# A change to a kernel

A Trainium2 kernel in raw Bass. Each change is traced through the code before it is run; then its result is given, and at the end why.

## The inputs

From the reference program:

~~~python
kernel_name = 'mk_perceiver_d1_seqx_r4_9c2898'
~~~

The reference program's inputs, by name, type and shape:

~~~text
x: float32 [16, 64, 1024]
ctx_4096: float32 [16, 1024, 1024]
L0_xattn_x1_scale: float32 [1]
L0_xattn_x1_zp: float32 [1]
L0_xattn_x2_scale: float32 [1]
L0_xattn_x2_zp: float32 [1]
L0_attn_Wqkv: float32 [1024, 1088]
L0_attn_Wo: float32 [1024, 1024]
L0_ffn_weight: float32 [1024, 1024]
L0_ffn_bias: float32 [1024]
L0_ffn_gate_w: float32 [8, 1024]
L0_ffn_in_channel_scale: float32 [8, 1024]
L0_ffn_out_channel_scale: float32 [8, 1024]
~~~

## The kernel

This version passes the check below. Parts that the changes do not touch are left out, as marked.

~~~python
from contextlib import ExitStack
import numpy as np
import concourse.bass as bass
from concourse import mybir
F32 = mybir.dt.float32
F16 = mybir.dt.float16
BF16 = mybir.dt.bfloat16
FP8 = mybir.dt.float8e4
I16 = mybir.dt.int16
I32 = mybir.dt.int32
ALU = mybir.AluOpType
ACT = mybir.ActivationFunctionType
AX = mybir.AxisListType
P = 128
B, S, H = 16, 64, 1024
TILES = B * S // P
NH, D = 32, 32
NQKV = NH * D + 2 * D
KT = H // P
E = 8
HALF = 512
EPS = 1e-5
NEG_INF = -1e30
SCALE = float(D) ** -0.5
C_W, C_LN, C_ATT, C_XS = 256.0, 1024.0, 16.0, 16.0
ITEMS = 8
RING = 4
UNITS = 66
def alibi_table():
    base = 2.0 ** (-2.0 ** (-(np.log2(NH) - 3)))
    slopes = (base ** np.arange(1, NH + 1, dtype=np.float64)).astype(np.float32)
    pos = np.arange(S, dtype=np.float32)
# ... lines 33 to 36 left out
class Step:
    T_ORDER = [("M", "PT00"), ("M", "PT01"), ("M", "PT10"), ("M", "PT11"), ("M", "Ta0"), ("M", "Ta1"),
               ("F", "T10"), ("F", "T11"), ("M", "T20"), ("M", "T21"), ("F", "Tk"), ("M", "rl"),
               ("F", "Tq0"), ("N", "T0"), ("F", "Tq1"), ("M", "rT"), ("M", "is0"), ("M", "is1")]
    def __init__(self, i, j, offset, used):
        self.i, self.j, self.offset, self.used = i, j, offset, used
        fixed = isinstance(i, int)
        self.next = not fixed or i + 1 < TILES
        self.front = not fixed or 0 <= i < TILES
        self.middle = not fixed or 1 <= i <= TILES
        self.back = not fixed or i >= 2
        has = {"N": self.next, "F": self.front, "M": self.middle}
        self.names = [n for r, n in self.T_ORDER if has[r]]
    def parity(self, ahead=0):
# ... lines 51 to 58 stand in the diff
        return (self.used[0] + self.names.index(name)) // 2 + self.used[1]
    def last_bank(self, back):
# ... lines 61 to 63 left out
def plain_step(i):
    n = 0
    for k in range(-1, i):
        has = {"N": k + 1 < TILES, "F": 0 <= k < TILES, "M": 1 <= k <= TILES}
        n += sum(has[r] for r, _ in Step.T_ORDER)
    return Step(i, 0, i, (n, 0))
def loop_step(j, offset):
    first, per = plain_step(1).used[0], len(Step.T_ORDER) // 2
    return Step(j * 2 + offset, j, offset, (first, (j * 2 + (offset - 1)) * per))
class Chain:
    def __init__(self, e, sem, per_round):
        self.e, self.sem, self.per_round = e, sem, per_round
        self.n, self.rounds = 0, 0
    def link(self, ins):
        ins.then_inc(self.sem, 1)
        self.n += 1
        self.e.wait_ge(self.sem, self.rounds + self.n)
def run_steps(e, first_half, second_half, chain=None):
    second_half(plain_step(-1))
    first_half(plain_step(0))
    second_half(plain_step(0))
    first_half(plain_step(1))
    rounds = (TILES - 2) // 2
    start = chain.n if chain else 0
    with e.Fori(0, rounds) as j:
        if chain:
            chain.rounds = j * chain.per_round
        for u in range(2):
            second_half(loop_step(j, 1 + u))
            first_half(loop_step(j, 2 + u))
        if chain:
            assert chain.n - start == chain.per_round, chain.n - start
    if chain:
        chain.n, chain.rounds = start + rounds * chain.per_round, 0
    for i in range(TILES - 1, TILES + 2):
        second_half(plain_step(i))
        if i < TILES + 1:
# ... lines 101 to 104 left out
def build(nc, x, context, s1_in, z1_in, s2_in, z2_in, wqkv, wo, w_t, bias, gate_t, in_scale,
          out_scale, alibi, part_mask, out):
    ctx = ExitStack()
    with ctx:
        def sb(name, shape, dt):
            return ctx.enter_context(nc.sbuf_tensor(name, shape, dt))
        def sem(name):
            return ctx.enter_context(nc.semaphore(name))
# ... lines 113 to 115 left out
        alibi_sb = sb("alibi_sb", [P, NH // 2 * S], F32)
        bias_sb = sb("bias_sb", [P, H], F32)
        gate_sb = sb("gate_sb", [P, KT, E], F32)
        insc = sb("insc", [4 * E, H], F16)
        outsc = sb("outsc", [4 * E, H], F16)
# ... lines 121 to 123 left out
        mask_sb = sb("mask_sb", [4 * E, 2], F32)
# ... lines 125 to 128 left out
        (qS1, qZ1, qS2, qZ2) = (quant[:, k:k + 1] for k in range(4))
        qpar = sb("qpar", [P, 10], F32)
        (qR1, qR2, qZi, qF, qZ2s, qS12, qC, qKf, qT1, qT2) = (qpar[:, k:k + 1] for k in range(10))
# ... lines 132 to 135 left out
        X = [sb(f"X{k}", [P, H], F32) for k in range(2)]
        X2 = sb("X2", [P, H], F32)
# ... lines 138 to 142 left out
        ln2T = sb("ln2T", [P, KT, P], F32)
        attT = [sb(f"attT_{p}", [P, KT, P], F16) for p in ("hi", "lo")]
# ... lines 145 to 148 left out
        Pr = sb("Pr", [P, 2, NH // 2 * S], F32)
        PT = [sb(f"PT_{p}", [P, 2, HALF], F16) for p in ("hi", "lo")]
        tok = sb("tok", [P, H], F32)
# ... lines 152 to 158 left out
        rs = sb("rs", [P, 4], F32)
        rstack = sb("rstack", [P, 4, E], F16)
        rT = sb("rT", [4 * E, P], F16)
        C = ctx.enter_context(nc.psum_tensor("C", [P, 2, HALF], F32))
        T = ctx.enter_context(nc.psum_tensor("T", [P, 2, HALF], F32))
# ... lines 164 to 169 stand in the diff
        s_out = sem("s_out")
        s_init = sem("s_init")
        s_prep = sem("s_prep")
        s_prepa = sem("s_prepa")
# ... lines 174 to 201 left out
        s_an = sem("s_an")
        s_Ta = sem("s_Ta")
        s_tahi = sem("s_tahi")
# ... lines 205 to 222 left out
        s_free = [sem(f"s_free{k}") for k in range(2)]
# ... lines 224 to 232 left out
        pieces = {0: [("qkv", k) for k in range(KT)],
                  1: [("wo", k) for k in range(KT // 2)] + [("ffn", k) for k in range(KT // 2)]}
        def uses(t, c):
            more = 0 if isinstance(t, int) and t == 0 else 2 if isinstance(t, int) and t == 1 else 4
            return t * 2 + (c // RING + more)
        def subtract_max(e, s, h, b):
            rows = Pr[:, b, h * HALF:(h + 1) * HALF].rearrange("p (g k) -> p g k", k=S)
# ... lines 240 to 245 stand in the diff
            def load_piece(slot, use, dst, src):
                at_least(e, s_rf[slot], use)
                e.dma_start(dst, src).then_inc(s_ld[slot], 16)
            e.dma_start(quant[:, 0:1], s1_in.rearrange("(o c) -> o c", o=1).broadcast_to([P, 1]))\
# ... lines 250 to 252 left out
            e.dma_start(quant[:, 2:3], s2_in.rearrange("(o c) -> o c", o=1).broadcast_to([P, 1]))\
                .then_inc(s_quant, 16)
            e.dma_start(quant[:, 3:4], z2_in.rearrange("(o c) -> o c", o=1).broadcast_to([P, 1]))\
                .then_inc(s_quant, 16)
# ... lines 257 to 276 stand in the diff
                            dst, src = ring[:, slot, 0:NQKV], wqkv_v[:, k, :]
                        else:
# ... lines 279 to 291 stand in the diff
                                     fill=1.0, base=0, pattern=[[-1, P]], channel_multiplier=1))
            for m in (*kbd, *vbd):
                link(e.memset(m[:, :, :], 0.0))
# ... lines 295 to 299 left out
            def inv_std(k, t, factor):
# ... lines 301 to 303 left out
                e.tensor_tensor(rstd[k][:, 2:3], rstd[k][:, 1:2], consts[:, factor:factor + 1],
                                ALU.mult).then_inc(s_rstd[k], 1)
            def first_half(s):
                if s.middle:
                    subtract_max(e, s, 0, 1)
                    subtract_max(e, s, 1, 1)
                for n in range(2):
                    if s.back:
                        cols = slice(n * HALF, (n + 1) * HALF)
                        e.wait_ge(s_fe, (s.i - 2) * 2 + n + 1)
                        if n == 0:
                            e.wait_ge(s_x2b, s.i - 1)
                        e.tensor_tensor(X2[:, cols], X2[:, cols], XL[:, cols], ALU.add).then_inc(s_y, 1)
            def second_half(s):
                if s.front:
# ... lines 319 to 329 stand in the diff
                    e.wait_ge(s_row, s.i + 2)
                    nx = X[s.parity(1)]
                    e.tensor_tensor(nx[:, :], nx[:, :], rowsum[:, 1:2].broadcast_to([P, H]), ALU.add)\
                        .then_inc(s_xc, 1)
            run_steps(e, first_half, second_half, chain)
        @block.scalar
        def _(e):
            def hi_part(dst, src, scale, done):
                e.activation(dst, src, ACT.Identity, scale=scale).then_inc(done, 1)
            def load_x(s):
                at_least(e, s_x2, s.i * 2)
                e.dma_start(X[s.parity(1)][:, :], x_v[bass.ds(s.i + 1, 1)].rearrange("o p h -> (o p) h"))\
                    .then_inc(s_x[s.parity(1)], 16)
            def conv(t, c):
                slot, use = c % RING, uses(t, c)
                e.wait_ge(s_ld[slot], (use + 1) * 16)
# ... lines 346 to 355 stand in the diff
                        dst, src, f, sc = Wqkv[0][:, k, :], ring[:, slot, 0:NQKV], ACT.Identity, C_W
                    else:
                        src = ring[:, slot, :].rearrange("p (k n) -> p k n", k=2)
                        dst = (Wo[0] if kind == "wo" else sgn)[:, 2 * k:2 * k + 2, :]
                        f, sc = (ACT.Identity, C_W) if kind == "wo" else (ACT.Sign, 1.0)
                    if kind == "ffn":
                        e.activation(dst, src, f, scale=sc, saturate=False).then_inc(s_rf[slot], 1)
                    else:
                        e.activation(dst, src, f, scale=sc).then_inc(s_whi, 1)
            def exp(s, h, b):
# ... lines 366 to 368 left out
                e.activation(Pr[:, b, cols], Pr[:, b, cols], ACT.Exp).then_inc(s_exp, 1)
# ... lines 370 to 378 left out
            def store(s):
                t = s.i - 2
                e.wait_ge(s_y, t * 2 + 2)
                e.dma_start(out_v[bass.ds(t, 1)].rearrange("o p h -> (o p) h"), X2[:, :])\
                    .then_inc(s_out, 16)
            def pt_hi(s, h, b):
                n = (s.i - 1) * 4 + 2 * h + b
# ... lines 386 to 397 stand in the diff
                if c == 0:
                    at_least(e, s_ffn, (s.i - 1) * 2)
                hi_part(T16[0][:, 4 * c:4 * c + 4, :].rearrange("p k t -> p (k t)"),
                        T[:, s.bank(f"T1{c}"), :], 1.0, s_t1hi)
# ... lines 402 to 406 left out
            def kv_copy(s):
                e.wait_ge(s_qkv, s.i * 3 + 1)
                at_least(e, s_Tq, s.i * 3)
                e.activation(q_sb[:, H:].rearrange("p (r d) -> p r d", r=4),
                             C[:, 0, 0:D].unsqueeze(1).broadcast_to([P, 4, D]), ACT.Identity,
                             scale=dq).then_inc(s_q, 1)
                at_least(e, s_pv, s.i * 4)
                for b in range(2):
                    for h in range(2):
                        last = e.activation(vbd[0][h * S:(h + 1) * S, b, h * D:(h + 1) * D],
                                            C[b * S:(b + 1) * S, 0, D:2 * D], ACT.Identity, scale=dq)
                last.then_inc(s_vhi, 1)
# ... lines 419 to 437 left out
            def t0_copy(s):
# ... lines 439 to 441 left out
                e.activation(aT[:, :, :].rearrange("p k t -> p (k t)"), T[:, bank, :].bitcast(BF16),
                             ACT.Identity).then_inc(s_free[bank], 1)
            def router_exp(s):
                m = s.i - 1
                e.wait_ge(s_nmx, m + 1)
                e.activation(rt[:, E:2 * E], rt[:, 0:E], ACT.Exp, bias=rs[:, 0:1]).then_inc(s_rexp, 1)
# ... lines 448 to 453 left out
            def xs_hi(s, c):
                m = s.i - 1
                e.wait_ge(s_xs, m * 2 + c + 1)
                if c == 0 and s.front:
                    e.wait_ge(s_qkv, s.i * 3 + 3)
# ... lines 459 to 469 stand in the diff
                    conv(s.i, 6)
                if b:
# ... lines 472 to 479 left out
                if f:
                    conv(s.i, 7)
# ... lines 482 to 516 stand in the diff
                    t2_copy(s, 0)
# ... lines 518 to 524 stand in the diff
                if f:
# ... lines 526 to 538 stand in the diff
            chain = Chain(e, s_dve, 2 * LINKS)
            link = chain.link
            def lo_part(dst, src, hi, scale, done):
                if scale == 1.0:
                    e.tensor_tensor(dst, src, hi, ALU.subtract).then_inc(done, 1)
                else:
# ... lines 545 to 558 stand in the diff
            link(e.tensor_tensor(qT1, qF, zfrac[:, 0, 0:1], ALU.subtract))
# ... lines 560 to 580 stand in the diff
                        hi, lo, src = Wqkv[0][:, k, :], Wqkv[1][:, k, :], ring[:, slot, 0:NQKV]
                    else:
                        hi, lo = (w[:, 2 * k:2 * k + 2, :] for w in Wo)
                        src = ring[:, slot, :].rearrange("p (k n) -> p k n", k=2)
                    lo_part(lo, src, hi, C_W, s_rf[slot])
            def stats(k, src, waits):
# ... lines 587 to 591 left out
            def norm(k, t, src, ins_done):
                e.wait_ge(s_rstd[k], t + 1)
# ... lines 594 to 600 stand in the diff
                else:
# ... lines 602 to 607 stand in the diff
                                accum_out=rowsum[:, 0:1]).then_inc(s_a, 1)
                e.wait_ge(s_a, t + 1)
                e.tensor_scalar(rowsum[:, 1:2], rowsum[:, 0:1], qKf, qC, ALU.add, ALU.mult)\
                    .then_inc(s_row, 1)
            def stats0(s):
                e.wait_ge(s_x[s.parity(1)], (s.pair(1) + 1) * 16)
                stats(0, X[s.parity(1)], lambda h: None)
            def clip(t, c):
                slot = c % RING
                e.wait_ge(s_rf[slot], uses(t, c) + 1)
                at_least(e, s_ctx, t * 4 + c // 2 - 1)
                e.tensor_scalar(b16[:, slot, :, :].rearrange("p k n -> p (k n)"), i16[:, c % 2, :],
                                -128.0, 127.0, ALU.max, ALU.min).then_inc(s_clip, 1)
            def x1(s):
                src = X[s.parity()]
                e.wait_ge(s_ctx, s.i * 4 + 4)
                e.wait_ge(s_xc, s.i + 1)
                e.scalar_tensor_tensor(src[:, :], C[:, :, :].rearrange("p a n -> p (a n)"), qS12,
                                       src[:, :], ALU.mult, ALU.add).then_inc(s_x1, 1)
# ... lines 627 to 638 left out
            def v_lo(s):
                e.wait_ge(s_vhi, s.i + 1)
                for b in range(2):
                    for h in range(2):
                        at = (slice(h * S, (h + 1) * S), b, slice(h * D, (h + 1) * D))
                        last = e.scalar_tensor_tensor(vbd[1][at], C[b * S:(b + 1) * S, 0, D:2 * D],
                                                      1.0 / (C_W * C_LN), vbd[0][at],
                                                      ALU.mult, ALU.subtract)
                last.then_inc(s_v, 1)
            def q_lo(s, c):
                e.wait_ge(s_qhi, s.i * 3 + (c + 1) % 3 + 1)
                if c < 2:
                    bank = s.bank(f"Tq{c}")
                    hi, lo = (t[:, :, 4 * c:4 * c + 4, :].rearrange("p b g t -> p g b t") for t in qT)
                    lo_part(lo, T[:, bank, :].rearrange("p (g b t) -> p g b t", b=2, t=S), hi, 1.0,
                            s_free[bank])
                else:
                    bank = s.bank("Tk")
                    for j in range(4):
                        at = (slice(32 * j, 32 * j + 32), slice(None), slice(S * j, S * j + S))
                        last = e.tensor_tensor(kbd[1][at], T[32 * j:32 * j + 32, bank, 0:P]
                                               .rearrange("p (b k) -> p b k", b=2), kbd[0][at],
                                               ALU.subtract)
# ... lines 662 to 667 stand in the diff
                                       ALU.mult, ALU.add).then_inc(s_stt, 1)
            def row_max(s, h, b):
                e.wait_ge(s_stt, (s.i - 1) * 4 + 2 * h + b + 1)
                e.tensor_reduce(mx[:, b, 8 * h:8 * h + 8], Pr[:, b, h * HALF:(h + 1) * HALF]
                                .rearrange("p (g k) -> p g k", k=S), AX.X, ALU.max).then_inc(s_mx, 1)
            def pt_lo(s, h, b):
                bank = s.bank(f"PT{h}{b}")
                e.wait_ge(s_pthi, (s.i - 1) * 4 + 2 * h + b + 1)
                lo_part(PT[1][:, b, :], T[:, bank, :], PT[0][:, b, :], 1.0, s_free[bank])
            def attn_rows(s, h, b):
                n = (s.i - 1) * 4 + 2 * h + b
                e.wait_ge(s_pv, n + 1)
                at_least(e, s_an, n)
                u = R[:, 2 * b + h, 0:4 * UNITS].rearrange("p (u w) -> p u w", w=UNITS)
                link(e.reciprocal(rcp[:, :, :], u[:, :, 2 * D:UNITS]))
                o = tok[:, (2 * b + h) * 256:(2 * b + h + 1) * 256]
                e.tensor_tensor(o.rearrange("p (u h d) -> p u h d", u=4, h=2),
# ... lines 685 to 696 stand in the diff
                e.wait_ge(s_wo, m * 2 + n + 1)
                at_least(e, s_out, m * 16)
                cols = slice(n * HALF, (n + 1) * HALF)
                e.scalar_tensor_tensor(X2[:, cols], R[:, n, :], 1.0 / (C_W * C_ATT), src[:, cols],
                                       ALU.mult, ALU.add).then_inc(s_x2, 1)
            def stats2(s):
                stats(2, X2, lambda h: e.wait_ge(s_x2, (s.i - 1) * 2 + h + 1))
            def norm2(s):
# ... lines 705 to 709 left out
                norm(2, m, X2, lambda ins: ins.then_inc(s_xl2, 1))
            def router_max(s):
                m, bank = s.i - 1, s.bank("rl")
                e.wait_ge(s_rl, m + 1)
                e.tensor_copy(rt[:, 0:E], T[:, bank, 0:E]).then_inc(s_free[bank], 1)
                e.wait_ge(s_free[bank], s.turn("rl") + 1)
                e.tensor_reduce(rs[:, 0:1], rt[:, 0:E], AX.X, ALU.max, negate=True).then_inc(s_nmx, 1)
# ... lines 717 to 737 left out
            def result(s, n):
# ... lines 739 to 742 left out
                e.scalar_tensor_tensor(XL[:, cols], R[:, 2 + n, :], 1.0 / C_XS, XL[:, cols],
                                       ALU.mult, ALU.mult).then_inc(s_fe, 1)
            def first_half(s):
                f, m, b = s.front, s.middle, s.back
                if m:
                    row_max(s, 0, 0)
                    subtract_max(e, s, 0, 0)
# ... lines 750 to 848 stand in the diff
                return bank
            def emptied(s, name):
                e.wait_ge(s_free[s.bank(name)], s.turn(name) + 1)
# ... lines 852 to 855 left out
            def t0(s):
# ... lines 857 to 859 left out
                for k in range(KT):
                    last = e.transpose(T[:, bank, :].bitcast(BF16)[:, k * P:(k + 1) * P],
                                       rows[:, k, :], ident_b[:, :])
                last.then_inc(s_T0, 1)
            def context(t, pair, s=None):
# ... lines 865 to 869 left out
                def products(k, lhs, first, last):
                    for n in range(2):
                        for b in range(2):
                            ins = e.matmul(C[b * S:(b + 1) * S, n, :], lhs(b),
# ... lines 874 to 884 left out
            def transposes(s, name, blocks, done):
                bank = bank_for(s, name)
                for n, src in enumerate(blocks):
                    last = e.transpose(T[:, bank, n * P:(n + 1) * P], src, ident[:, :])
                last.then_inc(done, 1)
            def t1(s):
                e.wait_ge(s_xl1, s.i + 1)
                for c in range(2):
# ... lines 893 to 913 stand in the diff
                if c < 2:
# ... lines 915 to 918 left out
            def scores(s, h, b):
# ... lines 920 to 925 left out
                for half in range(2):
                    pair = 2 * h + half
                    lhs = [t[:, b, 2 * pair:2 * pair + 2, :].rearrange("p g t -> p (g t)") for t in qT]
                    last = split_product(R[:, 2 * b + h, half * 256:(half + 1) * 256],
                                         lhs, [k[:, b, :] for k in kbd], True, True)
                last.then_inc(s_sc, 1)
# ... lines 932 to 939 left out
            def pv(s, h, b):
# ... lines 941 to 950 left out
                for n in range(4):
                    dst = R[:, 2 * b + h, n * UNITS:(n + 1) * UNITS]
# ... lines 953 to 970 stand in the diff
                if k == KT - 1:
                    last.then_inc(s_wo, 1)
# ... lines 973 to 978 left out
            def router(s):
# ... lines 980 to 982 left out
                for k in range(KT):
                    last = e.matmul(T[:, bank, 0:E], ln2T[:, k, :], gate_sb[:, k, :],
                                    start=k == 0, stop=k == KT - 1)
                last.then_inc(s_rl, 1)
# ... lines 987 to 992 left out
            def inscale(s, c):
                bank = bank_for(s, f"is{c}")
# ... lines 995 to 1001 stand in the diff
                                    start=True, stop=True)
                last.then_inc(s_is, 1)
            def outscale(s, n):
                bank = s.last_bank(1 - n)
                e.wait_ge(s_free[bank], s.turns_before(bank))
                if s.middle:
                    e.wait_ge(s_stt, (s.i - 1) * 4 + 2 + n)
                elif n == 0:
                    e.wait_ge(s_x2, TILES * 2)
                ins = e.matmul(R[:, n, :], rT[:, :], outsc[:, n * HALF:(n + 1) * HALF],
                               start=True, stop=True)
                if n == 1:
                    ins.then_inc(s_os, 1)
            def ffn(s, n, ks):
                for k in ks:
                    for part in range(2):
                        last = e.matmul(R[:, 2 + n, :], T16[part][:, k, :],
                                        sgn[:, k, n * HALF:(n + 1) * HALF],
# ... lines 1020 to 1026 stand in the diff
                    outscale(s, 0)
                    ffn(s, 0, low)
# ... lines 1029 to 1038 left out
                    pt(s, 1, 0)
                    pt(s, 1, 1)
# ... lines 1041 to 1080 stand in the diff
                if f:
                    tq(s, 1)
# ... lines 1083 to 1107 left out
    high = (np.arange(4 * E) // E % 2 == 0).astype(np.float32)
# ... lines 1109 to 1117 left out
~~~

## The check

Each version is built for the chip and then run in the instruction-level simulator with its race detector on. The run must end, and the outputs must be finite and agree with the reference within bounds. A version can fail by a data race, a semaphore race, a deadlock, NaN or inf, wrong values, a read of memory that it has not written, or a refusal by the build. The simulator fills memory that was never written with NaN and refuses most reads of bytes that still belong to an earlier tile.

## Change 1, to the kernel above

~~~diff
--- before.py
+++ after.py
@@ -51,8 +51,8 @@
         return (self.offset + ahead) % 2
     def pair(self, ahead=0):
         return self.j + (self.offset + ahead) // 2
-    def is_step(self, i):
-        return isinstance(self.i, int) and self.i == i
+    def is_step(self, *steps):
+        return isinstance(self.i, int) and self.i in steps
     def bank(self, name):
         return (self.used[0] + self.names.index(name)) % 2
     def turn(self, name):
@@ -164,6 +164,8 @@
         R = ctx.enter_context(nc.psum_tensor("R", [P, 4, HALF], F32))
         s_quant = sem("s_quant")
         s_const = sem("s_const")
+        s_bias = sem("s_bias")
+        s_warm = sem("s_warm")
         s_ld = [sem(f"s_ld{k}") for k in range(RING)]
         s_rf = [sem(f"s_rf{k}") for k in range(RING)]
         s_x = [sem(f"s_x{k}") for k in range(2)]
@@ -240,6 +242,10 @@
             e.wait_ge(s_mx, (s.i - 1) * 4 + 2 * h + b + 1)
             e.tensor_tensor(rows, rows, mx[:, b, 8 * h:8 * h + 8].unsqueeze(2).broadcast_to([P, 8, S]),
                             ALU.subtract).then_inc(s_sub[b], 1)
+        def attT_half(part, h):
+            return attT[part][:, 4 * h:4 * h + 4, :].rearrange("p g (b t) -> p b g t", b=2)
+        in_raw = X2[0:4 * E, :]
+        out_raw = ln2T[0:4 * E, :, :].rearrange("p k t -> p (k t)")
         block = ctx.enter_context(nc.Block())
         @block.sync
         def _(e):
@@ -257,20 +263,15 @@
             def first_half(s):
                 if not s.front:
                     return
+                if s.is_step(1):
+                    e.dma_start(bias_sb[:, :], bias.rearrange("(o n) -> o n", o=1)
+                                .broadcast_to([P, H])).then_inc(s_bias, 16)
                 for c in range(ITEMS):
                     pair, b = divmod(c, 2)
                     src = ctx_v[bass.ds(s.i * 2 + b, 1), :, pair * 2 * H:(pair + 1) * 2 * H]
                     load_piece(c % RING, uses(s.i, c), ring[:, c % RING, :],
                                src.rearrange("o p n -> (o p) n"))
-                if s.is_step(0):
-                    for dst, src in ((alibi_sb[:, :], alibi), (mask_sb[:, :], part_mask),
-                                     (bias_sb[:, :], bias.rearrange("(o n) -> o n", o=1).broadcast_to([P, H])),
-                                     (gate_sb[:, :, :], gate_t.rearrange("(k p) e -> p k e", p=P))):
-                        e.dma_start(dst, src).then_inc(s_const, 16)
-                    for k in range(4):
-                        e.dma_start(Pr[k * E:(k + 1) * E, 0, :], in_scale).then_inc(s_const, 16)
-                        e.dma_start(Pr[k * E:(k + 1) * E, 1, :], out_scale).then_inc(s_const, 16)
-                if any(s.is_step(i) for i in pieces):
+                if s.is_step(*pieces):
                     for n, (kind, k) in enumerate(pieces[s.i]):
                         slot = n % RING
                         if kind == "qkv":
@@ -279,13 +280,21 @@
                             dst = ring[:, slot, :].rearrange("p (k n) -> p k n", k=2)
                             src = (wo_v if kind == "wo" else wt_v)[:, 2 * k:2 * k + 2, :]
                         load_piece(slot, uses(s.i, ITEMS - 1) + 1 + n // RING, dst, src)
+                if s.is_step(0):
+                    for dst, src in ((alibi_sb[:, :], alibi), (mask_sb[:, :], part_mask),
+                                     (gate_sb[:, :, :], gate_t.rearrange("(k p) e -> p k e", p=P))):
+                        e.dma_start(dst, src).then_inc(s_const, 16)
+                    for dst, src in ((in_raw, in_scale), (out_raw, out_scale)):
+                        for k in range(4):
+                            e.dma_start(dst[k * E:(k + 1) * E, :], src).then_inc(s_const, 16)
             run_steps(e, first_half, lambda s: None)
             e.wait_ge(s_out, 16 * TILES)
-        ALL_CONST = 16 * (4 + 8)
+        ALL_CONST = 16 * (3 + 8)
         @block.gpsimd
         def _(e):
             chain = Chain(e, s_pool, 12)
             link = chain.link
+            e.memset(rs[:, 3:4], 0.0).then_inc(s_warm, 1)
             for m in (ident, ident_b, ident_h):
                 link(e.memset(m[:, :], 0.0))
                 link(e.affine_select(out=m[:, :], in_=m[:, :], compare_op=ALU.not_equal,
@@ -319,11 +328,11 @@
                     inv_std(1, s.i, 3)
                 if s.middle:
                     inv_std(2, s.i - 1, 2)
-                    if s.is_step(1):
-                        e.wait_ge(s_const, ALL_CONST)
                 if s.next:
                     inv_std(0, s.i + 1, 2)
                 if s.middle:
+                    if s.is_step(1):
+                        e.wait_ge(s_bias, 16)
                     e.wait_ge(s_xl2, s.i)
                     e.tensor_tensor(X2[:, :], X2[:, :], bias_sb[:, :], ALU.add).then_inc(s_x2b, 1)
                 if s.next:
@@ -346,10 +355,10 @@
                 at_least(e, s_clip, t * ITEMS + c - 1)
                 e.activation(i16[:, c % 2, :], ring[:, slot, :], ACT.Identity, scale=qR2,
                              bias=qZ2s).then_inc(s_rf[slot], 1)
-            def weights(s, wanted):
+            def weights(s, wanted, first=0, count=KT):
                 for n, (kind, k) in enumerate(pieces[s.i]):
                     slot = n % RING
-                    if kind != wanted:
+                    if kind != wanted or not first <= k < first + count:
                         continue
                     e.wait_ge(s_ld[slot], (uses(s.i, ITEMS - 1) + 2 + n // RING) * 16)
                     if kind == "qkv":
@@ -386,12 +395,12 @@
                 e.wait_ge(s_PT, n + 1)
                 at_least(e, s_pv, n - 1)
                 hi_part(PT[0][:, b, :], T[:, s.bank(f"PT{h}{b}"), :], 1.0, s_pthi)
-            def ta_hi(s, b):
+            def ta_hi(s, h):
                 m = s.i - 1
-                e.wait_ge(s_Ta, m * 2 + b + 1)
+                e.wait_ge(s_Ta, m * 2 + h + 1)
                 at_least(e, s_wo, m * 2)
-                e.activation(attT[0][:, :, b * S:(b + 1) * S],
-                             T[:, s.bank(f"Ta{b}"), :].rearrange("p (g t) -> p g t", t=S),
+                e.activation(attT_half(0, h), T[:, s.bank(f"Ta{h}"), :]
+                             .rearrange("p (b g t) -> p b g t", b=2, t=S),
                              ACT.Identity, scale=C_ATT).then_inc(s_tahi, 1)
             def t1_hi(s, c):
                 e.wait_ge(s_T1, s.i * 2 + c + 1)
@@ -459,11 +468,14 @@
                 if c == 0 and not s.front:
                     e.wait_ge(s_ffn, m * 2)
                 hi_part(T16[0][:, 4 * c:4 * c + 4, :], ln2T[:, 4 * c:4 * c + 4, :], 1.0, s_xshi)
-            e.wait_ge(s_prep, 1)
             def prepare_scales():
                 e.wait_ge(s_const, ALL_CONST)
-                e.activation(insc[:, :], Pr[0:4 * E, 0, :], ACT.Identity).then_inc(s_prepa, 1)
-                e.activation(outsc[:, :], Pr[0:4 * E, 1, :], ACT.Identity).then_inc(s_prepa, 1)
+                e.activation(insc[:, :], in_raw, ACT.Identity).then_inc(s_prepa, 1)
+                e.activation(outsc[:, :], out_raw, ACT.Identity).then_inc(s_prepa, 1)
+            e.wait_ge(s_warm, 1)
+            e.activation(rs[:, 2:3], rs[:, 3:4], ACT.Identity)
+            load_x(plain_step(-1))
+            e.wait_ge(s_prep, 1)
             def first_half(s):
                 f, m, b = s.front, s.middle, s.back
                 if f:
@@ -482,35 +494,42 @@
                 if m:
                     pt_hi(s, 1, 0)
                     pt_hi(s, 1, 1)
-                if s.is_step(0):
-                    prepare_scales()
-                    weights(s, "qkv")
+                if m:
+                    ta_hi(s, 0)
                 if s.is_step(1):
-                    weights(s, "wo")
-                if m:
-                    ta_hi(s, 0)
+                    weights(s, "wo", 0, 2)
+                if m:
                     ta_hi(s, 1)
+                if s.is_step(1):
+                    weights(s, "wo", 2, 2)
                 if b:
                     store(s)
+            def second_half(s):
+                f, m, n = s.front, s.middle, s.next
+                late = s.is_step(0, 1)
+                early = n and not late
+                if early:
+                    conv(s.i + 1, 0)
+                    conv(s.i + 1, 1)
+                    conv(s.i + 1, 2)
+                if s.is_step(0):
+                    load_x(s)
+                    weights(s, "qkv", 0, KT // 2)
+                if f:
+                    t1_hi(s, 0)
+                    t1_hi(s, 1)
+                if s.is_step(0):
+                    weights(s, "qkv", KT // 2)
+                if f:
+                    kv_copy(s)
+                if n and not s.is_step(-1, 0):
+                    load_x(s)
                 if s.is_step(1):
                     weights(s, "ffn")
-            def second_half(s):
-                f, m, n = s.front, s.middle, s.next
-                if n:
-                    conv(s.i + 1, 0)
-                    conv(s.i + 1, 1)
+                if early:
+                    conv(s.i + 1, 3)
                     if f:
-                        conv(s.i + 1, 2)
-                if f:
-                    t1_hi(s, 0)
-                    t1_hi(s, 1)
-                    kv_copy(s)
-                if n:
-                    load_x(s)
-                    if not f:
-                        conv(s.i + 1, 2)
-                    conv(s.i + 1, 3)
-                    conv(s.i + 1, 4)
+                        conv(s.i + 1, 4)
                 if f:
                     q_copy(s, 0)
                 if m:
@@ -518,7 +537,7 @@
                     t2_copy(s, 1)
                 if f:
                     q_hi(s, 2)
-                if n:
+                if early and f:
                     conv(s.i + 1, 5)
                 if m:
                     router_exp(s)
@@ -526,13 +545,29 @@
                     q_hi(s, 0)
                 if n:
                     t0_copy(s)
+                if s.is_step(-1):
+                    conv(s.i + 1, 4)
+                    conv(s.i + 1, 5)
                 if f:
                     q_copy(s, 1)
+                if late:
+                    conv(s.i + 1, 0)
+                    conv(s.i + 1, 1)
+                if f:
                     q_hi(s, 1)
+                if s.is_step(0):
+                    prepare_scales()
                 if m:
                     rt_copy(s)
+                if late:
+                    conv(s.i + 1, 2)
+                if m:
                     xs_hi(s, 0)
                     xs_hi(s, 1)
+                if late:
+                    conv(s.i + 1, 3)
+                    conv(s.i + 1, 4)
+                    conv(s.i + 1, 5)
             run_steps(e, first_half, second_half)
         @block.vector
         def _(e):
@@ -545,14 +580,15 @@
                     e.scalar_tensor_tensor(dst, src, scale, hi, ALU.mult, ALU.subtract)\
                         .then_inc(done, 1)
             e.wait_ge(s_quant, 4 * 16)
+            link(e.reciprocal(qR2, qS2))
+            link(e.tensor_scalar(qZ2s, qZ2, -128.0, None, ALU.add))
+            e.tensor_tensor(qS12, qS1, qS2, ALU.mult).then_inc(s_prep, 1)
+            e.wait_ge(s_prep, 1)
             link(e.reciprocal(qR1, qS1))
-            link(e.reciprocal(qR2, qS2))
             link(e.tensor_scalar(zi32[:, :], qZ1, 0.0, 255.0, ALU.max, ALU.min))
             link(e.tensor_copy(qZi, zi32[:, :]))
             link(e.tensor_tensor(qF, qZi, qZ1, ALU.subtract))
             link(e.tensor_scalar(zflag[:, :], qF, 0.0, None, ALU.not_equal))
-            link(e.tensor_scalar(qZ2s, qZ2, -128.0, None, ALU.add))
-            link(e.tensor_tensor(qS12, qS1, qS2, ALU.mult))
             link(e.scalar_tensor_tensor(qC, qZ2s, -1.0, qS12, ALU.mult, ALU.mult))
             link(e.tensor_scalar(qKf, qF, float(H), None, ALU.mult))
             link(e.tensor_copy(zfrac[:, 0, :], qF.broadcast_to([P, S])))
@@ -560,21 +596,19 @@
             link(e.tensor_copy(zfrac[:, 1, :], qT1.broadcast_to([P, S])))
             link(e.tensor_tensor(qT2, qT1, zfrac[:, 1, 0:1], ALU.subtract))
             e.tensor_copy(zfrac[:, 2, :], qT2.broadcast_to([P, S])).then_inc(s_prep, 1)
-            e.wait_ge(s_prep, 1)
+            e.wait_ge(s_prep, 2)
             def prepare_scales():
-                for k, sc in enumerate((insc, outsc)):
+                for k, (raw, sc) in enumerate(((in_raw, insc), (out_raw, outsc))):
                     e.wait_ge(s_prepa, k + 1)
-                    link(e.tensor_tensor(Pr[0:4 * E, k, :], Pr[0:4 * E, k, :], sc[:, :], ALU.subtract))
-                    link(e.tensor_scalar(Pr[0:4 * E, k, :], Pr[0:4 * E, k, :], mask_sb[:, 1:2], None,
-                                         ALU.mult))
-                    ins = e.scalar_tensor_tensor(sc[:, :], sc[:, :], mask_sb[:, 0:1],
-                                                 Pr[0:4 * E, k, :], ALU.mult, ALU.add)
+                    link(e.tensor_tensor(raw, raw, sc[:, :], ALU.subtract))
+                    link(e.tensor_scalar(raw, raw, mask_sb[:, 1:2], None, ALU.mult))
+                    ins = e.scalar_tensor_tensor(sc[:, :], sc[:, :], mask_sb[:, 0:1], raw,
+                                                 ALU.mult, ALU.add)
                     ins.then_inc(s_prep, 1)
-                e.wait_ge(s_prep, 3)
-            def weights(s):
+            def weights(s, first=0, count=KT):
                 for n, (kind, k) in enumerate(pieces[s.i]):
                     slot = n % RING
-                    if kind == "ffn":
+                    if kind == "ffn" or not first <= k < first + count:
                         continue
                     e.wait_ge(s_whi, {0: 0, 1: KT}[s.i] + n + 1)
                     if kind == "qkv":
@@ -594,7 +628,7 @@
                 ins = e.tensor_scalar(XL[:, :], src[:, :], mv[k][:, 0:1], rstd[k][:, 2:3],
                                       ALU.subtract, ALU.mult)
                 ins_done(ins)
-            def norm0(s):
+            def norm0(s, between=lambda: None):
                 src, t = X[s.parity(1)], s.i + 1
                 if s.middle:
                     e.wait_ge(s_T2, s.i * 2)
@@ -602,6 +636,7 @@
                     at_least(e, s_T1, s.i * 2 + 2)
                 norm(0, t, src, link)
                 link(e.tensor_scalar(aq[:, :], XL[:, :], qR1, qZ1, ALU.mult, ALU.add))
+                between()
                 link(e.tensor_scalar(aq[:, :], aq[:, :], 0.0, 255.0, ALU.max, ALU.min))
                 at_least(e, s_T0, t)
                 e.tensor_scalar(a16[:, :], aq[:, :], qZi, None, ALU.subtract, ALU.add,
@@ -662,6 +697,8 @@
                     last.then_inc(s_free[bank], 1)
             def scores_in(t, h, b):
                 e.wait_ge(s_sc, t * 4 + 2 * h + b + 1)
+                if isinstance(t, int) and t == 0:
+                    e.wait_ge(s_const, ALL_CONST)
                 at_least(e, s_PT, t * 4)
                 cols = slice(h * HALF, (h + 1) * HALF)
                 e.scalar_tensor_tensor(Pr[:, b, cols], R[:, 2 * b + h, :], SCALE, alibi_sb[:, cols],
@@ -685,12 +722,15 @@
                                 u[:, :, 0:2 * D].rearrange("p u (h d) -> p u h d", h=2),
                                 rcp[:, :, :].unsqueeze(3).broadcast_to([P, 4, 2, D]),
                                 ALU.mult).then_inc(s_an, 1)
-            def ta_lo(s, b):
-                bank = s.bank(f"Ta{b}")
-                e.wait_ge(s_tahi, (s.i - 1) * 2 + b + 1)
-                lo_part(attT[1][:, :, b * S:(b + 1) * S],
-                        T[:, bank, :].rearrange("p (g t) -> p g t", t=S),
-                        attT[0][:, :, b * S:(b + 1) * S], C_ATT, s_free[bank])
+            def ta_lo(s, h):
+                bank = s.bank(f"Ta{h}")
+                e.wait_ge(s_tahi, (s.i - 1) * 2 + h + 1)
+                for b in range(2):
+                    last = e.scalar_tensor_tensor(
+                        attT_half(1, h)[:, b, :, :],
+                        T[:, bank, b * 256:(b + 1) * 256].rearrange("p (g t) -> p g t", t=S),
+                        C_ATT, attT_half(0, h)[:, b, :, :], ALU.mult, ALU.subtract)
+                last.then_inc(s_free[bank], 1)
             def x2(s, n):
                 m = s.i - 1
                 src = X[s.parity(-1)]
@@ -750,99 +790,117 @@
                     row_max(s, 0, 1)
                     scores_in(s.i - 1, 1, 1)
                     row_max(s, 1, 0)
+                    pt_lo(s, 0, 0)
+                    pt_lo(s, 0, 1)
                     subtract_max(e, s, 1, 0)
                     row_max(s, 1, 1)
-                if f:
-                    clip(s.i, 5)
-                if m:
-                    pt_lo(s, 0, 0)
-                    pt_lo(s, 0, 1)
                 if b:
                     result(s, 0)
                 if m:
                     attn_rows(s, 0, 0)
                     attn_rows(s, 0, 1)
                 if f:
-                    clip(s.i, 6)
+                    clip(s.i, 5)
                 if m:
                     pt_lo(s, 1, 0)
                     pt_lo(s, 1, 1)
+                    ta_lo(s, 0)
                 if b:
                     result(s, 1)
+                if f:
+                    clip(s.i, 6)
+                    clip(s.i, 7)
                 if m:
                     attn_rows(s, 1, 0)
-                if s.is_step(0):
-                    clip(s.i, 7)
-                    prepare_scales()
-                    weights(s)
-                if s.is_step(1):
                     attn_rows(s, 1, 1)
-                    clip(s.i, 7)
-                    weights(s)
-                    ta_lo(s, 0)
-                    ta_lo(s, 1)
-                elif m:
-                    ta_lo(s, 0)
-                    attn_rows(s, 1, 1)
-                    if f:
-                        clip(s.i, 7)
-                    ta_lo(s, 1)
             def second_half(s):
                 f, m, n = s.front, s.middle, s.next
-                if n:
+                late = s.is_step(0, 1)
+                early = n and not late
+                if s.is_step(-1):
+                    stats0(s)
+                    norm0(s)
+                if early:
                     clip(s.i + 1, 0)
                 if f:
                     x1(s)
-                if n:
+                if s.is_step(1):
+                    weights(s, 0, 2)
+                if m:
+                    ta_lo(s, 1)
+                if s.is_step(0):
+                    weights(s, 0, 2)
+                if early:
                     clip(s.i + 1, 1)
                 if f:
                     norm1(s)
+                if s.is_step(0):
+                    weights(s, 2, 2)
+                if s.is_step(1):
+                    weights(s, 2, 2)
                 if m:
                     x2(s, 0)
                 if f:
                     t1_lo(s, 0)
                     t1_lo(s, 1)
+                if s.is_step(0):
+                    weights(s, 4, 4)
                 if m:
                     x2(s, 1)
                     stats2(s)
                 if f:
                     v_lo(s)
-                if n:
+                if early:
                     clip(s.i + 1, 2)
                 if m:
                     norm2(s)
-                if n:
+                if n and not s.is_step(-1):
                     stats0(s)
+                if early:
                     clip(s.i + 1, 3)
-                if n:
-                    norm0(s)
-                if f:
+                if n and not s.is_step(-1):
+                    norm0(s, lambda: q_lo(s, 2))
+                elif f:
                     q_lo(s, 2)
                 if m:
                     router_max(s)
                     router_probs(s)
                 if f:
                     q_lo(s, 0)
-                if n:
+                if late:
+                    clip(s.i + 1, 0)
+                    clip(s.i + 1, 1)
+                if early:
                     clip(s.i + 1, 4)
                 if f:
                     q_lo(s, 1)
                     scores_in(s.i, 0, 0)
                     scores_in(s.i, 0, 1)
+                if s.is_step(0):
+                    prepare_scales()
+                if late:
+                    clip(s.i + 1, 2)
                 if m:
                     xs(s, 0)
                     xs(s, 1)
                     xs_lo(s, 0)
                     xs_lo(s, 1)
+                if late:
+                    clip(s.i + 1, 3)
                 if f:
                     scores_in(s.i, 1, 0)
+                if late:
+                    clip(s.i + 1, 4)
             run_steps(e, first_half, second_half, chain)
         @block.tensor
         def _(e):
             e.wait_ge(s_init, 1)
-            e.wait_ge(s_prep, 1)
+            e.wait_ge(s_prep, 2)
             uneven = e.alloc_register("uneven")
             e.reg_load(uneven, zflag[0:1, 0:1])
+            low, high = range(KT // 2), range(KT // 2, KT)
+            def k_low(ks):
+                return ks[0] == 0
             def bank_for(s, name):
                 bank = s.bank(name)
                 at_least(e, s_free[bank], s.turn(name))
@@ -893,21 +951,20 @@
                     transposes(s, f"T1{c}", [XL[:, k * P:(k + 1) * P] for k in range(4 * c, 4 * c + 4)],
                                s_T1)
             def qkv(s, n, ks=range(KT)):
-                if n == 2:
+                if n == 2 and k_low(ks):
                     emptied(s, "T10")
                     emptied(s, "T11")
                     e.wait_ge(s_x1, s.i + 1)
-                    if s.is_step(0):
-                        for slot in range(RING):
-                            e.wait_ge(s_rf[slot], 4)
-                if n == 0:
+                if n == 0 and k_low(ks):
                     at_least(e, s_an, s.i * 4)
                 dst = (R[:, 2, :], R[:, 3, :], C[:, 0, 0:2 * D])[n]
                 cols = slice(n * HALF, min((n + 1) * HALF, NQKV))
                 for k in ks:
+                    if s.is_step(0) and n == 2:
+                        e.wait_ge(s_rf[k % RING], 3 + k // RING)
                     last = split_product(dst, [t[:, k, :] for t in T16], [w[:, k, cols] for w in Wqkv],
                                          k == 0, k == KT - 1)
-                if k == KT - 1:
+                if ks[-1] == KT - 1:
                     last.then_inc(s_qkv, 1)
             def tq(s, c):
                 e.wait_ge(s_q, s.i * 3 + (c + 1) % 3 + 1)
@@ -953,18 +1010,20 @@
                     lhs = [p[:, b, n * P:(n + 1) * P] for p in PT]
                     last = split_product(dst, lhs, [v[:, b, :] for v in vbd], True, True)
                 last.then_inc(s_pv, 1)
-            def ta(s, b):
-                e.wait_ge(s_an, (s.i - 1) * 4 + b + 3)
-                transposes(s, f"Ta{b}", [tok[:, b * HALF + n * P:b * HALF + (n + 1) * P]
-                                         for n in range(4)], s_Ta)
-            def project(s, n, ks=range(KT)):
-                if n == 0:
+            def ta(s, h):
+                e.wait_ge(s_an, (s.i - 1) * 4 + 2 * h + 2)
+                transposes(s, f"Ta{h}", [tok[:, b * HALF + n * P:b * HALF + (n + 1) * P]
+                                         for b in range(2) for n in (2 * h, 2 * h + 1)], s_Ta)
+            def project(s, n, ks):
+                if k_low(ks) and n == 0:
                     emptied(s, "Ta0")
+                if k_low(ks) and n == 1:
+                    e.wait_ge(s_an, (s.i - 1) * 4 + 3)
+                if not k_low(ks) and n == 0:
                     emptied(s, "Ta1")
-                    if s.is_step(1):
-                        for slot in range(RING):
-                            e.wait_ge(s_rf[slot], 7)
                 for k in ks:
+                    if s.is_step(1) and n == 0:
+                        e.wait_ge(s_rf[k // 2], 7)
                     last = split_product(R[:, n, :], [t[:, k, :] for t in attT],
                                          [w[:, k, n * HALF:(n + 1) * HALF] for w in Wo],
                                          k == 0, k == KT - 1)
@@ -995,7 +1054,7 @@
                 if c == 0:
                     emptied(s, "rT")
                     if s.is_step(1):
-                        e.wait_ge(s_prep, 3)
+                        e.wait_ge(s_prep, 4)
                 for k in range(4):
                     at = (4 * c + k) * P
                     last = e.matmul(T[:, bank, k * P:(k + 1) * P], insc[:, at:at + P], rT[:, :],
@@ -1020,7 +1079,6 @@
                                         start=k == 0 and part == 0, stop=k == KT - 1 and part == 1)
                 if k == KT - 1:
                     last.then_inc(s_ffn, 1)
-            low, high = range(KT // 2), range(KT // 2, KT)
             def first_half(s):
                 f, m, b = s.front, s.middle, s.back
                 if b:
@@ -1041,40 +1099,49 @@
                 if b:
                     ffn(s, 1, high)
                 if m:
+                    ta(s, 0)
                     pv(s, 1, 0)
-                    ta(s, 0)
+                if f:
+                    context(s.i, 2)
+                if m:
                     pv(s, 1, 1)
                 if f:
-                    context(s.i, 2)
-                if m:
+                    context(s.i, 3)
+                if m:
+                    project(s, 0, low)
                     ta(s, 1)
-                if f:
-                    context(s.i, 3)
-                if m:
-                    project(s, 0)
                     project(s, 1, low)
+                    project(s, 0, high)
             def second_half(s):
                 f, m, n = s.front, s.middle, s.next
                 if f:
                     t1(s)
                 if m:
                     project(s, 1, high)
-                if f:
+                if s.is_step(0):
+                    for k in range(KT):
+                        for c in (2, 0, 1):
+                            qkv(s, c, [k])
+                elif f:
                     qkv(s, 2)
                     qkv(s, 0)
                 if m:
                     t2(s)
                 if f:
-                    qkv(s, 1, low)
+                    if not s.is_step(0):
+                        qkv(s, 1, low[:1])
                     tq(s, 2)
+                    if not s.is_step(0):
+                        qkv(s, 1, low[1:])
                 if m:
                     router(s)
                 if f:
                     tq(s, 0)
+                if f and not s.is_step(0):
                     qkv(s, 1, high[:1])
                 if n:
                     t0(s)
-                if f:
+                if f and not s.is_step(0):
                     qkv(s, 1, high[1:])
                 if n:
                     context(s.i + 1, 0, s)
~~~

### Trace

1. Hunks in order.
- `is_step(*steps)`: several steps allowed.
- New `s_bias`, `s_warm`.
- `attT_half`; `in_raw` = X2 rows 0-31, `out_raw` = ln2T rows 0-31.
- sync: bias load moves to step 1 on `s_bias`; weight pieces precede the constants; scales go to the raw views; `ALL_CONST` = 176.
- gpsimd: memset of `rs[:, 3:4]`; waits on `s_bias`.
- scalar: `weights` ranges, `ta_hi` by h, `prepare_scales` moved, a dummy activation, early `load_x`, reordered `conv`.
- vector: shorter path to `s_prep` 1, later `s_prep` numbers, `between` in `norm0`, `ta_lo` by h, reordered `clip`/`pt_lo`/`weights`.
- tensor: per-k waits in `qkv` and `project`, `ta` by h, interleaved step 0, reordered projections.

2. `s_prep` counts. Increments: qS12 gives 1, the last zfrac copy gives 2, `prepare_scales` gives 3 and 4. Scalar waits 1 and uses qR2 and qZ2s, both linked before qS12. Vector and tensor wait 2, which covers zflag. `inscale` waits 4, so both scale tables are complete. All increments are on vector, in one order. qC reads qS12 after `e.wait_ge(s_prep, 1)`. Numbers agree.

3. Constants. Three plus eight DMAs of 16 make 176. Does every reader still wait? alibi: `scores_in` at t = 0 waits `ALL_CONST`. Mask and raw scales: scalar waits `ALL_CONST`, vector waits `s_prepa`. Gate: `router` first runs in step 1, on ln2T which scalar copies after its own `ALL_CONST` wait in step 0, so the order is carried. bias: gpsimd waits `s_bias` 16 before its only printed reader.

4. Can the later constants deadlock? Sync in step 0 loads qkv n = 0-3 at use 2 (needs conv 4-7, done by the end of the first half) and n = 4-7 at use 3 (needs vector `weights` for k = 0-3). Vector runs those after `x1` and around `norm1`, before any `scores_in` or `prepare_scales`. Neither needs a constant from that list. No cycle.

5. Reuse of X2 and ln2T as raw buffers. Their DMAs run in step 0; `x2` first writes X2 in step 1, on vector after `prepare_scales`. ln2T is next written by scalar `t2_copy` in step 1, which waits on a transpose of `norm2`'s result, a vector instruction after the last read of `out_raw`. The Trainium skill states that VectorE's queue is strict FIFO. The dropped wait `s_prep, 3` guarded no later vector read of insc or outsc; tensor waits 4.

6. `s_rf` arithmetic. uses(0,7) = 1, so qkv pieces are uses 2 and 3; waits of `3 + k // RING` give 3 for k < 4, 4 beyond. uses(1,7) = 5, so wo is use 6 and the wait is 7 with slot `k // 2`, two k per piece. ffn is use 7, tile 2 begins at 8. Correct.

7. Step -1. Scalar: conv 0, 1, 2, 3, then `t0_copy`, conv 4, 5. Vector: `stats0`, `norm0`, clips 0-4. conv 2 needs `s_clip` 1, which follows `norm0`; `norm0` needs X[0], whose load scalar issued before `s_prep`. clip 4 needs `s_ctx` 1, from context(0,0), which needs clips 0 and 1 and the T0 copy. conv 5 needs `s_clip` 4, clip 3. All progress.

8. Step 0 second half. Scalar: load_x, weights 0-3, t1_hi, weights 4-7, kv_copy. Vector: x1, weights 0-3 around norm1, t1_lo, weights 4-7. Scalar's weights 4-7 wait for loads released by vector's weights 0-3; t1_lo waits only for t1_hi, ahead of them. Tensor's `for c in (2, 0, 1)` at k = 7 increments `s_qkv` as 1, 2, 3 in the order expected. The three groups sit in banks C0, R2, R3, so no start flag clears another group's bits. `k_low([k])` is true only for k = 0, giving the x1 and emptied waits once.

9. Late clips in step 0. context(1,0) needs clips 0 and 1 of tile 1, and tq(1) follows it. Scalar issues conv 0 and 1 before q_hi(1); vector issues those clips before q_lo(1). No circle. conv 2 needs clip 0; conv 5 needs `s_clip` four past the tile, clip 3, issued before `scores_in(1,0)`. In step 1 conv 2 follows rt_copy, whose router inputs precede clip 2 on vector; xs follows clip 2 and conv 3 follows xs_hi.

10. `between` in `norm0`: q_lo(2) waits for q_hi(2). Scalar before q_hi(2) has conv 3 and 4 (needing clips up to 2, ahead of norm0) and t2_copy (needing norm2, also ahead). tq(2) needs kv_copy and a bank released by T20's copy. a16 and T0 come afterwards, and t0 follows tq(2) on tensor. Closed, with an intact chain count because q_lo adds no link.

11. First half of a middle step, say i = 3. Tensor: ta(0), pv(1,0), context 2, pv(1,1), context 3, project(0, low), ta(1), project(1, low), project(0, high). ta(0) waits `s_an` 10, the rows (0,0) and (0,1), before vector's pt_lo(1,·); its bank needs PT10 freed, by pt_lo(1,0). clip 5 comes before pt_lo(1,·), and conv 7 needs `s_clip` t*8+6, clip 5. clips 6 and 7 follow ta_lo(0), which needs only ta(0) and ta_hi(0). context 3 then goes. attn_rows(1,1) gives `s_an` 12 for ta(1).

12. R banks: project(0) overwrites R0 after `s_an` 10; project(1) waits `(i-1)*4 + 3` = 11, the rows (1,0) in R1. qkv(0) waits `s_an` 12 before R2, and R3 follows. Good.

13. pt_lo(0,·) now precedes subtract_max(1,0). Would exp(1,0) on scalar stand before pt_hi(0,0)? That order is in lines left out; printed lines show no cycle.

14. project(0, low) waits slots 0 and 1 at 7: vector weights(0,2) after x1, which needs context 3, already issued. Scalar converts wo 0-1 before ta_hi(1), so ta(1), behind that project, is reachable. project(0, high) needs ta_lo(1) and weights(2,2), neither requiring t1.

15. Layout of attT. Block order b then n in (2h, 2h+1) gives columns (b, g, t), matching `"p (b g t) -> p b g t"`, with g = 4h..4h+3. ta_lo's two instructions take 256 columns each; the last frees the bank. Project low reads k 0-3, half 0 only.

16. Warm-up: the dummy activation reads `rs[:, 3:4]` after `s_warm`. It writes column 2; later router work on vector follows scalar's `s_rexp`.

17. Weighing: no fault found. The riskiest access is `out_raw` in ln2T against t2_copy, closed by norm2's place after prepare_scales on vector. The residual risk is a slot-like cycle in step 13's unseen order. Forecast: it should pass.

Verdict before the run: it passes the check (chance of passing: 80 in 100).

### Result

The version deadlocked.

~~~text
DeadlockException: Deadlock detected!
simulate(): machine quiescent with 33 timeline(s) still parked — deadlock:
  core 0 I-121: parked on SemWait { wait: SyncWait { sync_type: semaphore, id: 108, ant_name: Some("s_rf0"), wait_mode: sem_ge_imm, wait_value: Some(7), wait_reg: None }, receive_overhead_ns: 0 }
  core 0 I-2539: parked on SemWait { wait: SyncWait { sync_type: semaphore, id: 108, ant_name: Some("s_rf0"), wait_mode: sem_ge_imm, wait_value: Some(7), wait_reg: None }, receive_overhead_ns: 29 }
  core 0 I-332: parked on SemWait { wait: SyncWait { sync_type: semaphore, id: 123, ant_name: Some("s_st1"), wait_mode: sem_ge_reg, wait_value: None, wait_reg: Some("Pool_tmp_329") }, receive_overhead_ns: 35 }
  core 0 I-4232: parked on SemWait { wait: SyncWait { sync_type: semaphore, id: 108, ant_name: So
~~~

## Trying a fix

I-121 and I-2539 are parked on s_rf0 for 7; that fits the sync load of ffn piece 0 and the wait in project(0, low). I-332 waits on s_st1; the line of I-4232 is cut. Slot 0 reaches 6 through conv(1, 4); only vector `weights` for wo 0 gives 7. The change moved it to second_half under `s.is_step(1)`. But run_steps runs second_half(1) as loop_step(j, 1), whose i is no int, so is_step(1) is false. Only first_half(1) gets plain_step(1). Scalar's ffn conversion is dead likewise, as are the s_bias wait and the s_prep 4 wait. All four get a live place: first_half(1), ahead of the tensor's and ring's needs. The 1 in `late` is dead but harmless: both engines take the loop order.

~~~diff
--- before.py
+++ after.py
@@ -317,4 +317,6 @@
                     subtract_max(e, s, 0, 1)
                     subtract_max(e, s, 1, 1)
+                if s.is_step(1):
+                    e.wait_ge(s_bias, 16)
                 for n in range(2):
                     if s.back:
@@ -332,6 +334,4 @@
                     inv_std(0, s.i + 1, 2)
                 if s.middle:
-                    if s.is_step(1):
-                        e.wait_ge(s_bias, 16)
                     e.wait_ge(s_xl2, s.i)
                     e.tensor_tensor(X2[:, :], X2[:, :], bias_sb[:, :], ALU.add).then_inc(s_x2b, 1)
@@ -503,4 +503,5 @@
                 if s.is_step(1):
                     weights(s, "wo", 2, 2)
+                    weights(s, "ffn")
                 if b:
                     store(s)
@@ -525,6 +526,4 @@
                 if n and not s.is_step(-1, 0):
                     load_x(s)
-                if s.is_step(1):
-                    weights(s, "ffn")
                 if early:
                     conv(s.i + 1, 3)
@@ -814,4 +813,6 @@
                     attn_rows(s, 1, 0)
                     attn_rows(s, 1, 1)
+                if s.is_step(1):
+                    weights(s)
             def second_half(s):
                 f, m, n = s.front, s.middle, s.next
@@ -825,6 +826,4 @@
                 if f:
                     x1(s)
-                if s.is_step(1):
-                    weights(s, 0, 2)
                 if m:
                     ta_lo(s, 1)
@@ -836,6 +835,4 @@
                     norm1(s)
                 if s.is_step(0):
-                    weights(s, 2, 2)
-                if s.is_step(1):
                     weights(s, 2, 2)
                 if m:
@@ -1018,4 +1015,6 @@
                 if k_low(ks) and n == 0:
                     emptied(s, "Ta0")
+                    if s.is_step(1):
+                        e.wait_ge(s_prep, 4)
                 if k_low(ks) and n == 1:
                     e.wait_ge(s_an, (s.i - 1) * 4 + 3)
@@ -1054,6 +1053,4 @@
                 if c == 0:
                     emptied(s, "rT")
-                    if s.is_step(1):
-                        e.wait_ge(s_prep, 4)
                 for k in range(4):
                     at = (4 * c + k) * P
~~~

Vector now raises slots 0 and 1 to 7 after attn_rows(1, 1). That frees project(0, low), ta(1), ta_hi(1) and scalar's wo 2 and 3, after which vector finishes slots 2 and 3. The ffn loads then go, and scalar raises each slot to 8 for tile 2. The bias and scale waits are live and cannot close a circle. The risk is a fault in the loop body, which the deadlock kept from running, or an ordering in left-out lines. Chance of passing: 80 in 100.

The patched version passed the check.

The run confirms that the deadlock is gone; the patched version was not run on a chip. The patch cures the fault: the missing increments are emitted. It gives up spreading the wo low parts over `x1` and `norm1`, and the later ffn conversion. No run tested the moved `s_bias` and `s_prep` waits alone; calling the latter dead is a guess, as `inscale`'s calls are left out. Giving step 1's second half an integer in `run_steps` would be another way; the loop's bounds would have to change with it.

## Why change 1 failed

A wait can be met only by an increment that is emitted, and a test on a fixed step emits nothing in a half that the driver calls with a loop step. The rule comes from `isinstance(self.i, int)` together with the calls in `run_steps`. Before the change, vector's `weights(s)` and scalar's `weights(s, "ffn")` stood in `first_half`, where step 1 is fixed. A chip would hang too, since the next instruction that could raise that semaphore is the conversion of tile 2, whose load stands behind sync's waiting ffn load; the Trainium skill's page on debugging hangs lists unsatisfiable semaphore waits as a cause.

The trace in hindsight. Step 14 failed. It let the wait for 7 be met by "vector weights(0,2) after x1", assuming that the test holds in step 1's second half. Step 6 recounted the numbers correctly but never asked whether the instruction giving the seventh increment is emitted. The last fixed calls before the loop, `second_half(plain_step(0))` and `first_half(plain_step(1))`, were printed.

Step 9's account of step 1 is false for the same reason: `late` is false there, so the early order is emitted, in the patched version too. Step 3 closed `bias_sb` on a wait that was not emitted; Pool's read had no printed wait on that load (not run). The patched version puts the wait in Pool's first half.

Steps 2 and 5 lean on `inscale` waiting for 4. The calls of `inscale` are in lines left out; `T_ORDER` puts its banks after that of `router`, which runs in the second half, so that wait was likely not emitted either. The patched version waits in `project`. Step 13's residual suspicion about `pt_lo` order was not the cause.

To carry over. When a change moves work under a test on a fixed step number, check in the driver that this half of that step is called with an integer and not from inside the loop. A wait whose incrementing instruction is never emitted deadlocks, however well its count adds up, unless another instruction that can still run raises that semaphore to the value.
